# A change to a kernel

A Trainium2 kernel in Tile for eight cores. Each change is traced through the code before it is run; then its result is given, and at the end why.

## The inputs

From the reference program:

~~~python
kernel_name = 'mk_seq_postln_d1_jaxref_r4_28171b'
~~~

The reference program's inputs, by name, type and shape, before any split over the cores:

~~~text
L0_attn_x: bfloat16 [8, 512, 512]
L0_attn_W: bfloat16 [512, 512]
L0_attn_target_W: bfloat16 [512, 512]
L0_attn_delta_W: bfloat16 [512, 512]
L0_ffn_W_syn: bfloat16 [2048, 512]
L0_ffn_b_syn: bfloat16 [2048]
L0_ffn_W_out: bfloat16 [512, 2048]
L0_ffn_b_out: bfloat16 [512]
L0_ffn_gamma: bfloat16 [512]
L0_ffn_beta: bfloat16 [512]
~~~

## The kernel

This version passes the check below. Lines that stand in the diff are not repeated here, as marked.

~~~python
from concourse import mybir
import concourse.bass as bass
from concourse.masks import make_identity
ALU = mybir.AluOpType
AF = mybir.ActivationFunctionType
AX = mybir.AxisListType
ET = mybir.EngineType
f16 = mybir.dt.float16
# ... lines 9 to 14 stand in the diff
LT_INIT = -(NSYN - CENTER)
EPS = 1e-5
ZQ = 1.2965
SLOPE = 1.0 / 352.6
SPAN = 64.0
def input_shard_spec():
    r = ("core_a", "core_b", "hbm")
    return {
        "L0_attn_x": (r, None, None),
        "L0_attn_W": (r, None),
        "L0_attn_delta_W": (r, None),
        "L0_ffn_W_syn": (r, None),
        "L0_ffn_W_out": (None, r),
    }
class Plan:
    LAT = 0.13
    def __init__(self):
        self.ops = []
        self.writer = {}
        self.readers = {}
    def add(self, eng, dur, fn, r=(), w=(), pri=0.0, after=0.0):
        i = len(self.ops)
        deps = set()
        for k in r:
            if k in self.writer:
                deps.add(self.writer[k])
            self.readers.setdefault(k, []).append(i)
        for k in w:
            if k in self.writer:
                deps.add(self.writer[k])
            deps.update(self.readers.get(k, ()))
            self.writer[k] = i
            self.readers[k] = []
        deps.discard(i)
# ... lines 49 to 87 stand in the diff
    x, W, dW = ins["L0_attn_x"], ins["L0_attn_W"], ins["L0_attn_delta_W"]
    Wsyn, Wout = ins["L0_ffn_W_syn"], ins["L0_ffn_W_out"]
    bsyn, bout = ins["L0_ffn_b_syn"], ins["L0_ffn_b_out"]
    gamma, beta = ins["L0_ffn_gamma"], ins["L0_ffn_beta"]
    out = outs[0]
    P = Plan()
    add = P.add
    with (
        tc.tile_pool(name="cst", bufs=1) as cst,
        tc.tile_pool(name="ps", bufs=1, space=bass.MemoryType.PSUM) as psp,
    ):
        def sb(name, shape, dt):
            return cst.tile(shape, dt, name=name)
        totS = sb("totS", [128, 8, 2], f32)
        totO = sb("totO", [128, 8, 2], f32)
        ST = sb("ST", [128, 8, 4, 64], f16)
        WS = [sb(f"WS{j}", [128, 8, 4, 128], f16) for j in range(2)]
        WO = sb("WO", [128, 8, 2, 512], f16)
        og = [sb(f"og{t}", [128, 8, 512], bf16) for t in range(4)]
        fl4 = lambda a: a[:].rearrange("p r a b -> p r (a b)")
        shared = [totS[:], totO[:], fl4(ST), fl4(WS[0]), fl4(WS[1]), fl4(WO)] + [o[:] for o in og]
        sname = ["totS", "totO", "ST", "WS0", "WS1", "WO", "og0", "og1", "og2", "og3"]
        pzb = [psp.tile([128, 2, 512], f32, name=f"pz{i}") for i in range(2)]
        ptb = [psp.tile([128, 1024], f16, name=f"pt{i}") for i in range(2)]
        pob = [psp.tile([128, 512], f32, name=f"po{i}") for i in range(2)]
        with (
            tc.manual_schedule(),
            tc.collective(replica_groups=ALL, shared_outs=shared, sems=10) as cc,
        ):
            sems = list(cc.sems)
            def gather(i, src, skey, us, pri):
                def f():
                    inc = cc.remote_dma_broadcast_einops(shared[i], src, remote_sem=sems[i], repeat="R p f -> S p R f")
# ... lines 121 to 159 stand in the diff
            partO = sb("partO", [128, 2], f32)
            add(DVE, 0.6, lambda: V.tensor_reduce(partS[:, 0:1], ws[:, 0, :], AX.X, ALU.add, apply_absolute_value=True), r=["ws"], w=["partSa"], pri=-30)
# ... lines 162 to 168 stand in the diff
                    for k in range(4):
                        PE.transpose(wsT[:, (j * 4 + k) * 128:(j * 4 + k + 1) * 128], ws[:, j, k * 128:(k + 1) * 128], idb[:])
            add(PEE, 0.85, tr_ws, r=["ws", "idb"], w=["pz0"], pri=-29)
            wsum = sb("wsum", [64, 512], f16)
            add(DVE, 0.34, lambda: V.tensor_tensor(wsum[:], wa[:], wd[:], ALU.add), r=["wa", "wd"], w=["wsum"], pri=-29)
            stl = sb("stl", [128, 256], f16)
            def tr_w():
                for k in range(4):
                    PE.transpose(ptb[0][:, k * 64:(k + 1) * 64], wsum[:, k * 128:(k + 1) * 128], idh[0:64, 0:64])
            add(PEE, 0.4, tr_w, r=["wsum", "idh"], w=["pt0"], pri=-28)
            add(ACT, 0.3, lambda: S.copy(stl[:], ptb[0][:, 0:256]), r=["pt0"], w=["stl"], pri=-28)
            gather(2, stl[:], "stl", 1.46, -28)
            add(DVE, 0.6, lambda: V.tensor_reduce(partO[:, 0:1], wo[:, 0:2, :], AX.XY, ALU.add, apply_absolute_value=True), r=["wo"], w=["partOa"], pri=-27)
# ... lines 182 to 204 stand in the diff
                    V.tensor_scalar(nth[:], sm[:], -0.5 * inv, -0.5e-8, ALU.mult, ALU.add)
                    V.tensor_scalar(sc[:], sm[:], inv, None, ALU.mult)
                add(DVE, 0.21, f, r=["sm" + nm], w=["sc" + nm], pri=pri)
                return th, nth, sc
            def quantise(src, skey, n, nm, sk, sck, pri):
                th, nth, sc = sk
                neg, pos, q = (sb(a + nm, [128, n], f16) for a in ("neg", "pos", "q"))
                d = 0.45 if n == 512 else 0.72
                add(DVE, d, lambda: V.tensor_scalar(neg[:], src, nth[:], sc[:], ALU.is_lt, ALU.mult), r=[skey, sck], w=["neg" + nm], pri=pri)
                add(DVE, d, lambda: V.tensor_scalar(pos[:], src, th[:], sc[:], ALU.is_gt, ALU.mult), r=[skey, sck], w=["pos" + nm], pri=pri)
                add(DVE, d * 0.8, lambda: V.tensor_tensor(q[:], pos[:], neg[:], ALU.subtract), r=["neg" + nm, "pos" + nm], w=["q" + nm], pri=pri)
                return q
            scS = scales(totS, "totS", "S", -26)
            qs = []
            for j in range(2):
                q = quantise(wsT[:, j * 512:(j + 1) * 512], "pz0", 512, f"s{j}", scS, "scS", -26 + 0.1 * j)
                qs.append(q)
                gather(3 + j, q[:], f"qs{j}", 2.92, -26)
            woT = psp_bf(pzb[1], bf16)
            def tr_wo():
                for k in range(4):
                    for j in range(2):
                        PE.transpose(woT[:, j * 512 + k * 128:j * 512 + (k + 1) * 128], wo[:, k, j * 128:(j + 1) * 128], idb[:])
            add(PEE, 0.85, tr_wo, r=["wo", "idb"], w=["pz1"], pri=-25)
            scO = scales(totO, "totO", "O", -24)
            q = quantise(woT[:, :], "pz1", 1024, "o", scO, "scO", -24)
            gather(5, q[:], "qo", 5.83, -24)
            sqa = sb("sqa", [128, 3], f32)
# ... lines 233 to 260 stand in the diff
                add(DVE, 0.13, lambda: V.tensor_scalar(nm[:], mv[:, 0:1], rs[:], -1.0, ALU.mult, ALU.mult), r=[kmv, krs], w=[knm], pri=pri - 0.01)
                return nm, knm
# ... lines 263 to 277 stand in the diff
                pk = f"pt{t % 2}"
                def tr1(t=t):
                    for k in range(4):
                        PE.transpose(ptb[t % 2][:, k * 128:(k + 1) * 128], x1[t][:, k * 128:(k + 1) * 128], idh[:])
                add(PEE, 0.28, tr1, r=[f"x1_{t}", "idh"], w=[pk], pri=pri)
                add(DVE, 0.33, lambda t=t: V.tensor_copy(x1T[t][:].rearrange("p k n -> p (k n)"), ptb[t % 2][:, 0:512]), r=[pk], w=[f"x1T_{t}"], pri=pri)
                add(POOL, 1.1, lambda t=t: G.tensor_tensor(xb[t][:], x1[t][:], bet[:], ALU.add), r=[f"x1_{t}", "bet"], w=[f"xb_{t}"], pri=5 + t)
            grp = lambda ap: ap.rearrange("p (g f) -> p g f", f=2)
            zb = [sb(f"z{t}", [128, NSYN], f16) for t in range(4)]
            mb = [sb(f"m{t}", [128, NSYN], f16) for t in range(4)]
            hTb = [sb(f"hT{i}", [128, 16, 128], f16) for i in range(2)]
            zs_all = []
# ... lines 290 to 311 stand in the diff
                zs, kzs = zs_all[t]
                zm, kzm = small()
                add(DVE, 0.07, lambda zm=zm, zs=zs: V.tensor_tensor(zm[:], zs[:, 0:1], zs[:, 1:2], ALU.add), r=[kzs + "0", kzs + "1"], w=[kzm], pri=pri - 0.5)
                st, kst = small((128, 6))
                add(DVE, 0.13, lambda st=st, zm=zm: V.tensor_scalar(st[:, 2:3], zm[:], 1.0 / NSYN, k1[:], ALU.mult, ALU.add), r=[kzm, "k1"], w=[kst + "t"], pri=pri - 0.5)
                def count(s, ks, on_act, pri=pri, z=z, msk=msk, zr=zr, mk=mk):
                    if on_act:
                        raw, kraw = small()
                        add(ACT, 2.0, lambda: S.activation(junk[:], z[:], AF.Sign, scale=-1.0, bias=s[:, 2:3], accum_out=raw[:]), r=zr + [ks + "t"], w=[kraw], pri=pri)
# ... lines 321 to 327 stand in the diff
                        add(DVE, 0.13, lambda ns=ns, st=st: V.scalar_tensor_tensor(ns[:, 2:3], st[:, 3:4], kk2[:, 2:3], st[:, 2:3], ALU.mult, ALU.add), r=[kst + "t", kst + "e", "k1"], w=[kns + "t"], pri=pri - 0.5)
                        def bracket(st=st):
                            V.tensor_tensor(st[:, 0:2], st[:, 2:4], kk2[:, 0:2], ALU.add)
                            V.tensor_tensor(st[:, 4:6], st[:, 2:4], kk2[:, 0:2], ALU.subtract)
                        add(DVE, 0.14, bracket, r=[kst + "t", kst + "e", "k1"], w=[kst + "b"], pri=pri - 0.2)
                    up, kup = small((128, 1), i32)
                    spri = pri - 0.5 if it > 0 else pri - 0.2
                    add(DVE, 0.07, lambda up=up, st=st: V.tensor_scalar(up[:], st[:, 3:4], 0.0, None, ALU.is_lt), r=[kst + "e"], w=[kup], pri=spri)
                    dst = grp(ns[:])[:, 0:3:2, :]
                    add(DVE, 0.07, lambda dst=dst, st=st: V.tensor_copy(dst, grp(st[:, 0:4])), r=[kst + "t", kst + "e", kst + "b"], w=[kns + "b"], pri=spri + 0.01)
                    add(DVE, 0.075, lambda dst=dst, st=st, up=up: V.copy_predicated(dst, up[:].unsqueeze(2).broadcast_to([128, 2, 2]), grp(st[:, 2:6])), r=[kst + "t", kst + "e", kst + "b", kup], w=[kns + "b"], pri=spri)
                    if it > 0:
                        df, kdf = small((128, 2))
                        rc, krc = small()
                        u, ku = small()
                        add(DVE, 0.07, lambda df=df, ns=ns: V.tensor_tensor(df[:], ns[:, 0:2], ns[:, 4:6], ALU.subtract), r=[kns + "b"], w=[kdf], pri=spri)
                        add(DVE, 0.075, lambda rc=rc, df=df: V.reciprocal(rc[:], df[:, 1:2]), r=[kdf], w=[krc], pri=spri)
                        add(DVE, 0.13, lambda u=u, df=df, rc=rc, ns=ns: V.scalar_tensor_tensor(u[:], df[:, 0:1], rc[:], ns[:, 1:2], ALU.mult, ALU.mult), r=[kdf, krc, kns + "b"], w=[ku], pri=spri)
                        add(DVE, 0.07, lambda ns=ns, u=u: V.tensor_tensor(ns[:, 2:3], ns[:, 0:1], u[:], ALU.subtract), r=[kns + "b", ku], w=[kns + "t"], pri=spri)
                    if it == 3:
                        e2, ke2 = small((128, 2))
                        inw, kin = small((128, 2), i32)
                        ev = grp(ns[:])[:, 0:3:2, 1]
                        add(DVE, 0.07, lambda e2=e2, ev=ev: V.tensor_tensor(e2[:], ev, ev, ALU.mult), r=[kns + "b"], w=[ke2], pri=spri + 0.01)
                        add(DVE, 0.07, lambda e2=e2, inw=inw: V.tensor_scalar(inw[:], e2[:], 16.0, None, ALU.is_le), r=[ke2], w=[kin], pri=spri + 0.01)
# ... lines 353 to 399 stand in the diff
                ob = sb(f"ob{t}", [128, 512], bf16)
                add(DVE, 0.32, lambda ob=ob, r2=r2, mv=mv, rs=rs: V.tensor_scalar(ob[:], r2[:], mv[:, 0:1], rs[:], ALU.subtract, ALU.mult), r=[kr, kmv, krs], w=[f"ob{t}"], pri=lp)
# ... lines 402 to 408 stand in the diff
        ap = ap.rearrange("p a b -> p (a b)")
    return ap.bitcast(dt)[:, 0:1024]
~~~

## The check

Each version is built for the chip and then run in the instruction-level simulator with its race detector on. The run must end, and the outputs must be finite and agree with the reference within bounds. A version can fail by a data race, a semaphore race, a deadlock, NaN or inf, wrong values, a read of memory that it has not written, or a refusal by the build. The simulator fills memory that was never written with NaN and refuses most reads of bytes that still belong to an earlier tile. Tile gives a tile its slot at its first write; tiles of one tag take their slots in the order in which the code first writes them, while other ready work may be reordered; a deadlock over slots is found when the kernel is built. The race detector takes semaphore waits and drains, with what follows from them, as order. Queue order serves between TensorE's matmuls and transposes, except in the row-tile case below; on another engine it does not order a compute instruction's write after an earlier compute instruction's read, whatever the distance. It also counts as data races, when nothing orders them, two engines on one PSUM bank and 32-partition quadrant, reads included; two matmuls from different row tiles of one tiling mode into one bank and quadrant; and two Pool instructions in which different Q7 cores both read or both write the same 16 partitions, the cores being counted from each operand's start partition. A wait on an engine's compute instruction covers its earlier compute instructions. Most reads of SBUF or PSUM bytes last written under another tensor's name are refused, padding included.

## Change 1, to the kernel above

~~~diff
--- before.py
+++ after.py
@@ -9,6 +9,7 @@
 bf16 = mybir.dt.bfloat16
 f32 = mybir.dt.float32
 i32 = mybir.dt.int32
+i16 = mybir.dt.int16
 ALL = [list(range(8))]
 NSYN = 2048
 CENTER = 199.5
@@ -49,39 +50,56 @@
         self.ops.append(dict(eng=eng, dur=dur, fn=fn, deps=deps, pri=pri, after=after))
     def order(self):
         n = len(self.ops)
-        done = [None] * n
-        start = [None] * n
-        free = {}
-        left = set(range(n))
-        seq = []
-        while left:
-            cand = []
-            for i in left:
-                o = self.ops[i]
-                if any(done[d] is None for d in o["deps"]):
-                    continue
-                rdy = max([done[d] + self.LAT for d in o["deps"]], default=0.0)
-                cand.append((max(rdy, free.get(o["eng"], 0.0)), o["pri"], i))
-            t = min(c[0] for c in cand)
-            eng = self.ops[min(cand)[2]]["eng"]
-            best = min((c[1], c[0], c[2]) for c in cand if self.ops[c[2]]["eng"] == eng and c[0] <= t + 0.05)
-            i = best[2]
+        done, start, need = [None] * n, [None] * n, [0] * n
+        users = [[] for _ in range(n)]
+        ready = {}
+        for i, o in enumerate(self.ops):
+            need[i] = len(o["deps"])
+            for d in o["deps"]:
+                users[d].append(i)
+            if not need[i]:
+                ready[i] = 0.0
+        free, seq = {}, []
+        while ready:
+            best = None
+            t = 1e30
+            at = {}
+            for i, rdy in ready.items():
+                at[i] = max(rdy, free.get(self.ops[i]["eng"], 0.0))
+                key = (at[i], self.ops[i]["pri"], i)
+                if best is None or key < best:
+                    best = key
+            t, eng = best[0], self.ops[best[2]]["eng"]
+            _, s, i = min((self.ops[c]["pri"], at[c], c) for c in ready if self.ops[c]["eng"] == eng and at[c] <= t + 0.05)
             o = self.ops[i]
-            s = best[1]
-            free[o["eng"]] = s + o["dur"]
-            done[i] = s + o["dur"] + o["after"]
-            start[i] = s
-            left.remove(i)
+            free[eng] = s + o["dur"]
+            done[i], start[i] = s + o["dur"] + o["after"], s
+            del ready[i]
             seq.append(i)
-        self.start, self.done, self.free = start, done, free
+            for u in users[i]:
+                need[u] -= 1
+                if not need[u]:
+                    ready[u] = max(done[d] + self.LAT for d in self.ops[u]["deps"])
+        self.start, self.done, self.seq = start, done, seq
         return seq
-    def emit(self):
-        for i in self.order():
-            if self.ops[i]["fn"] is not None:
-                self.ops[i]["fn"]()
+    def emit(self, fill):
+        seq = self.order()
+        last = 0.0
+        for i in seq:
+            o = self.ops[i]
+            if o["eng"] == PEE:
+                fill(last, self.start[i], i)
+                last = self.start[i] + o["dur"]
+            if o["fn"] is not None:
+                o["fn"]()
 DVE, ACT, POOL, PEE, SP = "DVE", "ACT", "POOL", "PE", "SP"
 MM = 0.263
 TR = 0.066
+CFG = dict(
+    priA=[-15, -14, -2.75, -2.55], priC=[-3, -2.9, -2.8, -2.7, -2.6, -2.5, -2.4, -2.3], priZ=[-3, -2.9, -2.8, -2.7, -2.6, -2.5, -2.4, -2.3],
+    pri=[0.0, 1.0, 2.0, 3.0], cnt=["DDDDD", "ADDDD", "AADDD", "AAADD"], y=[DVE] * 4,
+    hid=[(DVE, DVE)] * 4, ev=[(ACT, ACT)] * 4, ln=[ACT, ACT, ACT, DVE], fix=0.3,
+)
 def kernel(tc, ins, outs):
     nc = tc.nc
     V, S, G, PE = nc.vector, nc.scalar, nc.gpsimd, nc.tensor
@@ -121,39 +139,44 @@
                     cc.wait_inc(sems[i], inc, acquire=[shared[i]])
                 add(POOL, 0.06, f, r=[skey], w=["trig" + sname[i]], pri=pri, after=0.7)
                 add("DMA", us, None, r=["trig" + sname[i]], w=[sname[i]], pri=pri, after=1.3)
-            def load(name, shape, dt, src, us, pri, view=None):
-                t = sb(name, shape, dt)
-                dst = t[:] if view is None else view(t)
-                add(SP, 0.06, lambda: nc.sync.dma_start(out=dst, in_=src), w=["ld" + name], pri=pri, after=0.9)
+            def load(name, shape, dt, src, us, pri, view=None, eng=SP, r=()):
+                t = sb(name, shape, dt) if shape else None
+                dst = t[:] if view is None else (view(t) if shape else view)
+                q = nc.sync if eng == SP else nc.scalar
+                late = ["partSb"] if eng == ACT else []
+                add(eng, 0.06, lambda: q.dma_start(out=dst, in_=src), r=late + list(r), w=["ld" + name], pri=pri, after=1.0)
                 add("DMA", us, None, r=["ld" + name], w=[name], pri=pri, after=0.9)
                 return t
+            wa = load("wa", [64, 512], bf16, W[:, :], 0.2, -30.3)
+            wd = load("wd", [64, 512], bf16, dW[:, :], 0.2, -30.2)
             ws = load("ws", [128, 2, 512], bf16, Wsyn[:, :].rearrange("(j p) d -> p j d", p=128), 0.8, -30)
-            wa = load("wa", [64, 512], bf16, W[:, :], 0.2, -29.9)
-            wd = load("wd", [64, 512], bf16, dW[:, :], 0.2, -29.8)
-            wo = load("wo", [128, 4, 256], bf16, Wout[:, :].rearrange("(k p) n -> p k n", p=128), 0.8, -29.7)
-            xs = load("xs", [128, 4, 512], bf16, x[0, :, :].rearrange("(t p) i -> p t i", p=128), 1.6, -29.6)
-            bsr = load("bsr", [1, 8, 2, 128], bf16, bsyn[:].unsqueeze(0), 0.02, -29.5, lambda t: t[:].rearrange("o r j p -> o (r j p)"))
-            bor = load("bor", [1, 512], bf16, bout[:].unsqueeze(0), 0.02, -29.4)
-            bsq = load("bsq", [128, 16], bf16, bsyn[:].rearrange("(p f) -> p f", p=128), 0.06, -29.3)
-            gam = load("gam", [128, 512], bf16, gamma[:].unsqueeze(0).broadcast_to([128, 512]), 0.4, -29.2)
-            bet = load("bet", [128, 512], bf16, beta[:].unsqueeze(0).broadcast_to([128, 512]), 0.4, -29.1)
+            xs = sb("xs", [128, 4, 512], bf16)
+            xv = x[0, :, :].rearrange("(t p) i -> p t i", p=128)
+            load("xs0", None, None, xv[:, 0:2, :], 0.8, -29.9, xs[:, 0:2, :])
+            load("xs1", None, None, xv[:, 2:4, :], 0.8, -29.8, xs[:, 2:4, :], ACT)
+            bsr = load("bsr", [1, 8, 2, 128], bf16, bsyn[:].unsqueeze(0), 0.02, -29.7, lambda t: t[:].rearrange("o r j p -> o (r j p)"))
+            wo = load("wo", [128, 4, 256], bf16, Wout[:, :].rearrange("(k p) n -> p k n", p=128), 0.8, -29.7, None, ACT)
+            bsq = load("bsq", [128, 16], bf16, bsyn[:].rearrange("(p f) -> p f", p=128), 0.06, -29.6, None, ACT)
+            bor = load("bor", [1, 512], bf16, bout[:].unsqueeze(0), 0.02, -20, None, ACT)
+            gam = load("gam", [128, 512], bf16, gamma[:].unsqueeze(0).broadcast_to([128, 512]), 0.4, 3, None, SP, ["trigWO"])
+            bet = load("bet", [128, 512], bf16, beta[:].unsqueeze(0).broadcast_to([128, 512]), 0.4, 3, None, SP, ["trigWO"])
             idh = sb("idh", [128, 128], f16)
             idb = sb("idb", [128, 128], bf16)
             ones1 = sb("ones1", [1, 128], bf16)
             onesf = sb("onesf", [128, 128], f32)
-            epst = sb("epst", [128, 1], f32)
             iot = sb("iot", [128, 8], f32)
+            dz = sb("dz", [128, 512], f16)
+            add(DVE, 0.25, lambda: V.memset(dz[:], 0.0), w=["dz"], pri=-60)
             kk2 = sb("kk2", [128, 3], f32)
             add(ACT, 1.3, lambda: S.preload_act_table_set("sqrt_and_others"), pri=-50)
             add(POOL, 1.6, lambda: make_identity(nc, idh[:]), w=["idh"], pri=-50)
             def consts():
                 V.memset(onesf[:], 1.0)
                 V.memset(ones1[:], 1.0)
-                V.memset(epst[:], EPS)
                 V.memset(kk2[:, 1:2], -SPAN)
                 for k in range(8):
                     V.memset(iot[:, k:k + 1], k - 3.5)
-            add(DVE, 0.9, consts, w=["ones1", "onesf", "epst", "iot", "kk2c"], pri=-50)
+            add(DVE, 0.9, consts, w=["ones1", "onesf", "iot", "kk2c"], pri=-50)
             add(DVE, 0.11, lambda: V.tensor_copy(idb[:], idh[:]), r=["idh"], w=["idb"], pri=-40)
             junk = sb("junk", [128, 2048], f16)
             partS = sb("partS", [128, 2], f32)
@@ -162,7 +185,6 @@
             add(ACT, 0.62, lambda: S.activation(junk[:, 0:512], ws[:, 1, :], AF.Abs, accum_out=partS[:, 1:2]), r=["ws"], w=["partSb"], pri=-30)
             add(POOL, 0.0, None, r=["partSa", "partSb"], w=["partS"], pri=-30)
             gather(0, partS[:], "partS", 0.03, -30)
-            wsT = pzb[0][:].bitcast(bf16)[:, 0, :].rearrange("p (j k n) -> p j k n", j=2, k=4) if False else None
             wsT = psp_bf(pzb[0], bf16)
             def tr_ws():
                 for j in range(2):
@@ -182,23 +204,23 @@
             add(ACT, 0.62, lambda: S.activation(junk[:, 0:512], wo[:, 2:4, :].rearrange("p k n -> p (k n)"), AF.Abs, accum_out=partO[:, 1:2]), r=["wo"], w=["partOb"], pri=-27)
             add(POOL, 0.0, None, r=["partOa", "partOb"], w=["partO"], pri=-27)
             gather(1, partO[:], "partO", 0.03, -27)
-            xT = sb("xT", [128, 4, 512], bf16)
+            xT = sb("xT", [128, 4, 4, 128], bf16)
             for h in range(2):
                 pk = f"pt{1 - h}"
                 pb = psp_bf(ptb[1 - h], bf16)
                 def tr_x(h=h, pb=pb):
-                    for kk in range(2):
-                        for t in range(4):
-                            k = 2 * h + kk
-                            PE.transpose(pb[:, (kk * 4 + t) * 128:(kk * 4 + t + 1) * 128], xs[:, t, k * 128:(k + 1) * 128], idb[:])
-                add(PEE, 0.6, tr_x, r=["xs", "idb"], w=[pk], pri=-20)
-                add(ACT, 0.9, lambda h=h, pb=pb: S.copy(xT[:, 2 * h:2 * h + 2, :].rearrange("p k t -> p (k t)"), pb[:, :]), r=[pk], w=[f"xT{h}"], pri=-20)
+                    for tt in range(2):
+                        for k in range(4):
+                            PE.transpose(pb[:, (tt * 4 + k) * 128:(tt * 4 + k + 1) * 128], xs[:, 2 * h + tt, k * 128:(k + 1) * 128], idb[:])
+                add(PEE, 0.6, tr_x, r=[f"xs{h}", "idb"], w=[pk], pri=-20)
+                add(ACT, 0.9, lambda h=h, pb=pb: S.copy(xT[:, 2 * h:2 * h + 2, :, :].rearrange("p t k n -> p (t k n)"), pb[:, :]), r=[pk], w=[f"xT{h}"], pri=-20)
             def scales(tot, tkey, nm, pri):
-                ps = pob[0] if nm == "S" else pob[1]
-                pkey = "po0" if nm == "S" else "po1"
-                add(PEE, 0.14, lambda: PE.matmul(ps[:, 0:16], lhsT=onesf[:], rhs=tot[:].rearrange("p r f -> p (r f)"), start=True, stop=True), r=[tkey, "onesf"], w=[pkey], pri=pri)
+                c0 = 0 if nm == "S" else 16
+                ps = pzb[1][:, 1, c0:c0 + 16]
+                pkey = "pz1" + nm
+                add(PEE, 0.14, lambda: PE.matmul(ps, lhsT=onesf[:], rhs=tot[:].rearrange("p r f -> p (r f)"), start=True, stop=True), r=[tkey, "onesf"], w=[pkey], pri=pri)
                 sm, th, nth, sc = (sb(a + nm, [128, 1], f32) for a in ("sm", "th", "nth", "sc"))
-                add(DVE, 0.08, lambda: V.tensor_reduce(sm[:], ps[:, 0:16], AX.X, ALU.add), r=[pkey], w=["sm" + nm], pri=pri)
+                add(DVE, 0.08, lambda: V.tensor_reduce(sm[:], ps, AX.X, ALU.add), r=[pkey], w=["sm" + nm], pri=pri)
                 inv = 1.0 / (NSYN * 512)
                 def f():
                     V.tensor_scalar(th[:], sm[:], 0.5 * inv, 0.5e-8, ALU.mult, ALU.add)
@@ -233,28 +255,28 @@
             add(ACT, 0.62, lambda: S.activation(junk[:, 0:512], qs[0][:], AF.Square, scale=1.0 / 16.0, accum_out=sqa[:, 0:1]), r=["qs0"], w=["sq0"], pri=-5)
             add(ACT, 0.62, lambda: S.activation(junk[:, 0:512], qs[1][:], AF.Square, scale=1.0 / 16.0, accum_out=sqa[:, 1:2]), r=["qs1"], w=["sq1"], pri=-5)
             add(ACT, 0.3, lambda: S.activation(junk[:, 0:16], bsq[:], AF.Square, scale=1.0 / (NSYN ** 0.5), accum_out=sqa[:, 2:3]), r=["bsq"], w=["sq2"], pri=-5)
-            add(PEE, 0.1, lambda: PE.matmul(pob[0][:, 0:3], lhsT=onesf[:], rhs=sqa[:], start=True, stop=True), r=["sq0", "sq1", "sq2", "onesf"], w=["po0"], pri=-5)
+            add(PEE, 0.1, lambda: PE.matmul(pzb[1][:, 1, 32:35], lhsT=onesf[:], rhs=sqa[:], start=True, stop=True), r=["sq0", "sq1", "sq2", "onesf"], w=["pz1V"], pri=-5)
             var0, sig, k1 = (sb(a, [128, 1], f32) for a in ("var0", "sig", "k1"))
-            add(DVE, 0.08, lambda: V.tensor_reduce(var0[:], pob[0][:, 0:3], AX.X, ALU.add), r=["po0"], w=["var0"], pri=-5)
-            add(ACT, 0.1, lambda: S.activation(sig[:], var0[:], AF.Sqrt), r=["var0"], w=["sig"], pri=-5)
+            add(DVE, 0.08, lambda: V.tensor_reduce(var0[:], pzb[1][:, 1, 32:35], AX.X, ALU.add), r=["pz1V"], w=["var0"], pri=-5)
+            add(POOL, 0.1, lambda: G.tensor_scalar(sig[:], var0[:], 0.5, None, ALU.pow), r=["var0"], w=["sig"], pri=-5)
             def kconst():
                 V.tensor_scalar(k1[:], sig[:], ZQ, None, ALU.mult)
                 V.tensor_scalar(kk2[:, 0:1], sig[:], -SPAN * SLOPE, None, ALU.mult)
                 V.tensor_scalar(kk2[:, 2:3], sig[:], -SLOPE, None, ALU.mult)
             add(DVE, 0.21, kconst, r=["sig", "kk2c"], w=["k1"], pri=-5)
             uid = [0]
+            fcur, fcand = sb("fcur", [128, 1], i16), sb("fcand", [128, 1], i16)
+            fcnt = sb("fcnt", [128, 1], f32)
             def small(shape=(128, 1), dt=f32):
                 uid[0] += 1
                 return sb(f"sm_{uid[0]}", list(shape), dt), f"sm_{uid[0]}"
             def ln_stats(src, skey, pri):
                 st, kst = small((128, 6))
                 mv, kmv = small((128, 2))
-                sd, ksd = small()
                 rs, krs = small()
                 add(DVE, 0.6, lambda: V.bn_stats(st[:], src), r=[skey], w=[kst], pri=pri)
                 add(DVE, 0.075, lambda: V.bn_aggr(mv[:], st[:]), r=[kst], w=[kmv], pri=pri - 0.01)
-                add(ACT, 0.19, lambda: S.activation(sd[:], mv[:, 1:2], AF.Sqrt, bias=epst[:]), r=[kmv, "epst"], w=[ksd], pri=pri - 0.01)
-                add(DVE, 0.075, lambda: V.reciprocal(rs[:], sd[:]), r=[ksd], w=[krs], pri=pri - 0.01)
+                add(POOL, 0.1, lambda: G.tensor_scalar(rs[:], mv[:, 1:2], EPS, -0.5, ALU.add, ALU.pow), r=[kmv], w=[krs], pri=pri - 0.01)
                 return mv, kmv, rs, krs
             def neg_mean(mv, kmv, rs, krs, pri):
                 nm, knm = small()
@@ -263,15 +285,16 @@
             x1 = [sb(f"x1_{t}", [128, 512], f16) for t in range(4)]
             xb = [sb(f"xb_{t}", [128, 512], f16) for t in range(4)]
             x1T = [sb(f"x1T_{t}", [128, 4, 128], f16) for t in range(4)]
+            phase = {}
             for t in range(4):
-                pri = -15 + t
+                pri = CFG["priA"][t]
                 y, yk = pob[t % 2], f"po{t % 2}"
                 def mmA(t=t, y=y):
-                    tok = slice(t * 128, (t + 1) * 128)
                     for k in range(4):
-                        PE.matmul(y[:], lhsT=xT[:, k, tok], rhs=ST[:, :, k, :], start=(k == 0), stop=False)
-                        PE.matmul(y[:, k * 128:(k + 1) * 128], lhsT=xT[:, k, tok], rhs=idb[:], start=False, stop=(k == 3))
-                add(PEE, 2.1, mmA, r=["xT0", "xT1", "ST", "idb"], w=[yk], pri=pri)
+                        PE.matmul(y[:], lhsT=xT[:, t, k, :], rhs=ST[:, :, k, :], start=(k == 0), stop=False)
+                        PE.matmul(y[:, k * 128:(k + 1) * 128], lhsT=xT[:, t, k, :], rhs=idb[:], start=False, stop=(k == 3))
+                add(PEE, 4 * MM + 4 * TR, mmA, r=[f"xT{t // 2}", "ST", "idb"], w=[yk], pri=pri)
+                phase[len(P.ops) - 1] = 1
                 mv, kmv, rs, krs = ln_stats(y[:], yk, pri)
                 nm, knm = neg_mean(mv, kmv, rs, krs, pri)
                 add(ACT, 0.66, lambda t=t, y=y, rs=rs, nm=nm: S.activation(x1[t][:], y[:], AF.Identity, scale=rs[:], bias=nm[:]), r=[yk, krs, knm], w=[f"x1_{t}"], pri=pri)
@@ -290,22 +313,27 @@
             for t in range(4):
                 zs, kzs = small((128, 2))
                 zs_all.append((zs, kzs))
-            order = [(0, 0), (1, 0), (0, 1), (1, 1), (2, 0), (2, 1), (3, 0), (3, 1)]
+            order = [(0, 0), (0, 1), (1, 0), (1, 1), (2, 0), (2, 1), (3, 0), (3, 1)]
             for n, (t, j) in enumerate(order):
-                pk = f"pz{n % 2}"
-                pb = pzb[n % 2]
-                def mmC(t=t, j=j, pb=pb):
+                i = n % 2
+                pk = [f"pz{i}a", f"pz{i}b"] + ([] if n > 1 else ["pz0"] if n == 0 else ["pz1", "pz1S", "pz1O", "pz1V"])
+                pb = pzb[i]
+                def mmB(t=t, j=j, pb=pb):
                     for b in range(2):
                         PE.matmul(pb[:, b, :], lhsT=ones1[:], rhs=bsr[:, 4 * b:4 * b + 4, j, :], start=True, stop=False)
+                def mmC(t=t, j=j, pb=pb):
                     for k in range(4):
                         for b in range(2):
                             PE.matmul(pb[:, b, :], lhsT=x1T[t][:, k, :], rhs=WS[j][:, 4 * b:4 * b + 4, k, :], start=False, stop=(k == 3))
-                add(PEE, 10 * MM, mmC, r=[f"x1T_{t}", f"WS{j}", "bsr", "ones1"], w=[pk], pri=-3 + 0.1 * n)
+                pri = CFG["priC"][n]
+                add(PEE, 2 * MM, mmB, r=["bsr", "ones1"], w=pk, pri=pri)
+                phase[len(P.ops) - 1] = 1
+                add(PEE, 8 * MM, mmC, r=[f"x1T_{t}", f"WS{j}"], w=pk, pri=pri)
+                phase[len(P.ops) - 1] = 1
                 zs, kzs = zs_all[t]
-                add(ACT, 1.0, lambda t=t, j=j, pb=pb, zs=zs: S.activation(zb[t][:, j * 1024:(j + 1) * 1024], pb[:].rearrange("p b n -> p (b n)"), AF.Copy, accum_out=zs[:, j:j + 1]), r=[pk], w=[f"z{t}_{j}", kzs + str(j)], pri=-3 + 0.1 * n)
-            act_rounds = [(), (0,), (0, 1), (0, 1, 2)]
+                add(ACT, 1.0, lambda t=t, j=j, pb=pb, zs=zs: S.activation(zb[t][:, j * 1024:(j + 1) * 1024], pb[:].rearrange("p b n -> p (b n)"), AF.Copy, accum_out=zs[:, j:j + 1]), r=pk, w=[f"z{t}_{j}", kzs + str(j)], pri=CFG["priZ"][n])
             for t in range(4):
-                pri = float(t)
+                pri = CFG["pri"][t]
                 z, msk = zb[t], mb[t]
                 zr = [f"z{t}_0", f"z{t}_1"]
                 mk = f"m{t}"
@@ -321,7 +349,7 @@
                         add(DVE, 0.07, lambda: V.tensor_scalar(s[:, 3:4], raw[:], 0.5, LT_INIT + NSYN / 2, ALU.mult, ALU.add), r=[kraw], w=[ks + "e"], pri=pri - 0.5)
                     else:
                         add(DVE, 1.2, lambda: V.tensor_scalar(msk[:], z[:], s[:, 2:3], LT_INIT, ALU.is_lt, ALU.add, accum_out=s[:, 3:4]), r=zr + [ks + "t"], w=[ks + "e", mk], pri=pri)
-                count(st, kst, 0 in act_rounds[t])
+                count(st, kst, CFG["cnt"][t][0] == "A")
                 for it in range(4):
                     ns, kns = small((128, 6))
                     if it == 0:
@@ -353,47 +381,67 @@
                         add(DVE, 0.075, lambda ns=ns, inw=inw: V.copy_predicated(ns[:, 2:3], inw[:, 0:1], ns[:, 0:1]), r=[kin, kns + "b"], w=[kns + "t"], pri=spri)
                         add(DVE, 0.075, lambda ns=ns, inw=inw: V.copy_predicated(ns[:, 2:3], inw[:, 1:2], ns[:, 4:5]), r=[kin, kns + "b"], w=[kns + "t"], pri=spri)
                     st, kst = ns, kns
-                    count(st, kst, it + 1 in act_rounds[t])
-                last = t == 3
+                    count(st, kst, CFG["cnt"][t][it + 1] == "A")
                 cand, kcand = small((128, 8))
                 T, kT = small()
                 cj, kcj = small((128, 8))
-                add(DVE, 1.14, lambda z=z, msk=msk: V.tensor_tensor(msk[:], z[:], msk[:], ALU.mult), r=zr, w=[mk], pri=pri)
+                okr, kok = small()
+                flg, kflg = small((1, 1), i32)
+                add(DVE, 0.07, lambda okr=okr, st=st: V.tensor_tensor(okr[:], st[:, 3:4], st[:, 3:4], ALU.mult), r=[kst + "e"], w=[kok], pri=pri - 0.4)
+                add(DVE, 0.07, lambda okr=okr: V.tensor_scalar(okr[:], okr[:], 14.0, None, ALU.is_lt), r=[kok], w=[kok], pri=pri - 0.4)
+                add(PEE, 0.05, lambda okr=okr: PE.matmul(pob[1][0:1, 0:1], lhsT=okr[:], rhs=onesf[:, 0:1], start=True, stop=True), r=[kok, "onesf"], w=["po1"], pri=pri - 0.5)
+                add(DVE, 0.07, lambda flg=flg: V.tensor_scalar(flg[:], pob[1][0:1, 0:1], 127.5, None, ALU.is_lt), r=["po1"], w=[kflg], pri=pri - 0.4)
+                ye, he = CFG["y"][t], CFG["hid"][t]
+                add(ye, 1.14 if ye == DVE else 4.0, lambda z=z, msk=msk, ye=ye: (V if ye == DVE else G).tensor_tensor(msk[:], z[:], msk[:], ALU.mult), r=zr, w=[mk], pri=pri)
                 add(DVE, 2.2, lambda cand=cand, msk=msk: V.max(cand[:], msk[:]), r=[mk], w=[kcand], pri=pri)
                 add(DVE, 0.14, lambda cj=cj, st=st, cand=cand, T=T: V.scalar_tensor_tensor(cj[:], iot[:], st[:, 3:4], cand[:], ALU.is_equal, ALU.mult, accum_out=T[:]), r=["iot", kst + "e", kcand], w=[kT], pri=pri - 0.5)
+                def repair(z=z, msk=msk, T=T, flg=flg):
+                    rv = V.value_load(flg[0:1, 0:1], min_val=0, max_val=1)
+                    for case in tc.Switch({ET.DVE: rv}, 2):
+                        if case == 1:
+                            V.memset(fcur[:], 0)
+                            for b in range(14, -1, -1):
+                                V.tensor_scalar(fcand[:], fcur[:], 1 << b, None, ALU.add)
+                                V.tensor_copy(T[:], fcand[:].bitcast(f16))
+                                V.tensor_scalar(msk[:], z[:], T[:], 0.0, ALU.is_ge, ALU.add, accum_out=fcnt[:])
+                                V.tensor_scalar(fcnt[:], fcnt[:], 203.5, float(1 << b), ALU.is_gt, ALU.mult)
+                                V.tensor_tensor(fcur[:], fcur[:], fcnt[:], ALU.add)
+                            V.tensor_copy(T[:], fcur[:].bitcast(f16))
+                add(DVE, CFG["fix"], repair, r=[kT, kflg], w=[kT, mk], pri=pri - 0.5)
                 add(DVE, 0.66, lambda z=z, msk=msk, T=T: V.tensor_scalar(msk[:], z[:], T[:], None, ALU.is_ge), r=zr + [kT], w=[mk], pri=pri - 0.3)
-                if last:
-                    add(DVE, 1.14, lambda z=z, msk=msk: V.tensor_tensor(msk[:], z[:], msk[:], ALU.mult), r=zr, w=[mk], pri=pri - 0.3)
-                else:
-                    add(POOL, 4.0, lambda z=z, msk=msk: G.tensor_tensor(msk[:], z[:], msk[:], ALU.mult), r=zr, w=[mk], pri=pri)
                 hT, kh = hTb[t % 2], f"hT{t % 2}"
+                o, ok = pzb[t // 2][:, t % 2, :], f"pz{t // 2}" + "ab"[t % 2]
                 for h in range(2):
+                    eng = he[h]
+                    hs = slice(h * 1024, (h + 1) * 1024)
+                    add(eng, 0.57 if eng == DVE else 2.0, lambda z=z, msk=msk, eng=eng, hs=hs: (V if eng == DVE else G).tensor_tensor(msk[:, hs], z[:, hs], msk[:, hs], ALU.mult), r=zr + [mk], w=[mk + str(h)], pri=pri - 0.3)
                     def trh(h=h, msk=msk):
                         for c in range(8):
                             PE.transpose(ptb[h][:, c * 128:(c + 1) * 128], msk[:, (h * 8 + c) * 128:(h * 8 + c + 1) * 128], idh[:])
-                    add(PEE, 8 * TR, trh, r=[mk, "idh"], w=[f"pt{h}"], pri=pri - 0.5)
-                    add(ACT, 0.9, lambda h=h, hT=hT: S.copy(hT[:, h * 8:(h + 1) * 8, :].rearrange("p c n -> p (c n)"), ptb[h][:]), r=[f"pt{h}"], w=[kh + str(h)], pri=pri - 0.5)
-                o, ok = pob[t % 2], f"po{t % 2}"
+                    add(PEE, 8 * TR, trh, r=[mk + str(h), "idh"], w=[f"pt{h}"], pri=pri - 0.5)
+                    ee = CFG["ev"][t][h]
+                    add(ee, 0.9 if ee == ACT else 0.6, lambda h=h, hT=hT, ee=ee: (S.copy if ee == ACT else V.tensor_copy)(hT[:, h * 8:(h + 1) * 8, :].rearrange("p c n -> p (c n)"), ptb[h][:]), r=[f"pt{h}"], w=[kh + str(h)], pri=pri - 0.5)
+                def mmD0(o=o, t=t):
+                    PE.matmul(o, lhsT=ones1[:], rhs=bor[:], start=True, stop=False)
+                    for k in range(4):
+                        PE.matmul(o[:, k * 128:(k + 1) * 128], lhsT=x1T[t][:, k, :], rhs=idh[:], start=False, stop=False)
                 def mmD(h, o=o, hT=hT, t=t):
-                    if h == 0:
-                        PE.matmul(o[:], lhsT=ones1[:], rhs=bor[:], start=True, stop=False)
-                        for k in range(4):
-                            PE.matmul(o[:, k * 128:(k + 1) * 128], lhsT=x1T[t][:, k, :], rhs=idh[:], start=False, stop=False)
                     for c in range(8 * h, 8 * h + 8):
-                        PE.matmul(o[:], lhsT=hT[:, c, :], rhs=WO[:, c % 8, c // 8, :], start=False, stop=(c == 15))
-                add(PEE, 9 * MM + 4 * TR, lambda mmD=mmD: mmD(0), r=[kh + "0", "WO", "bor", f"x1T_{t}", "idh", "ones1"], w=[ok], pri=pri - 0.5)
+                        PE.matmul(o, lhsT=hT[:, c, :], rhs=WO[:, c % 8, c // 8, :], start=False, stop=(c == 15))
+                add(PEE, MM + 4 * TR, mmD0, r=["bor", f"x1T_{t}", "idh", "ones1"], w=[ok], pri=pri - 0.6)
+                add(PEE, 8 * MM, lambda mmD=mmD: mmD(0), r=[kh + "0", "WO"], w=[ok], pri=pri - 0.5)
                 add(PEE, 8 * MM, lambda mmD=mmD: mmD(1), r=[kh + "1", "WO"], w=[ok], pri=pri - 0.5)
                 lp = pri - 0.4
-                mv, kmv, rs, krs = ln_stats(o[:], ok, lp)
+                mv, kmv, rs, krs = ln_stats(o, ok, lp)
                 g2, kg = sb(f"g2_{t}", [128, 512], f16), f"g2_{t}"
                 r2, kr = sb(f"r2_{t}", [128, 512], f16), f"r2_{t}"
-                if last:
-                    add(DVE, 0.7, lambda g2=g2, o=o, mv=mv: V.scalar_tensor_tensor(g2[:], o[:], mv[:, 0:1], gam[:], ALU.subtract, ALU.mult), r=[ok, kmv, "gam"], w=[kg], pri=lp)
+                if CFG["ln"][t] == DVE:
+                    add(DVE, 0.7, lambda g2=g2, o=o, mv=mv: V.scalar_tensor_tensor(g2[:], o, mv[:, 0:1], gam[:], ALU.subtract, ALU.mult), r=[ok, kmv, "gam"], w=[kg], pri=lp)
                     add(DVE, 0.66, lambda r2=r2, g2=g2, rs=rs, t=t: V.scalar_tensor_tensor(r2[:], g2[:], rs[:], xb[t][:], ALU.mult, ALU.add), r=[kg, krs, f"xb_{t}"], w=[kr], pri=lp)
                 else:
                     nm, knm = neg_mean(mv, kmv, rs, krs, lp)
                     w2, kw = sb(f"w2_{t}", [128, 512], f16), f"w2_{t}"
-                    add(ACT, 0.66, lambda w2=w2, o=o, rs=rs, nm=nm: S.activation(w2[:], o[:], AF.Identity, scale=rs[:], bias=nm[:]), r=[ok, krs, knm], w=[kw], pri=lp)
+                    add(ACT, 0.66, lambda w2=w2, o=o, rs=rs, nm=nm: S.activation(w2[:], o, AF.Identity, scale=rs[:], bias=nm[:]), r=[ok, krs, knm], w=[kw], pri=lp)
                     add(POOL, 1.1, lambda g2=g2, w2=w2: G.tensor_tensor(g2[:], w2[:], gam[:], ALU.mult), r=[kw, "gam"], w=[kg], pri=pri - 0.5)
                     add(POOL, 1.1, lambda r2=r2, g2=g2, t=t: G.tensor_tensor(r2[:], g2[:], xb[t][:], ALU.add), r=[kg, f"xb_{t}"], w=[kr], pri=pri - 0.5)
                 mv, kmv, rs, krs = ln_stats(r2[:], kr, lp)
@@ -402,7 +450,18 @@
                 gather(6 + t, ob[:], f"ob{t}", 2.92, pri - 0.6)
                 add(SP, 0.06, lambda t=t: nc.sync.dma_start(out=out[:, t * 128:(t + 1) * 128, :].rearrange("r p d -> p r d"), in_=og[t][:]), r=[f"og{t}"], w=[f"st{t}"], pri=pri, after=0.9)
                 add("DMA", 3.15, None, r=[f"st{t}"], w=[f"out{t}"], pri=pri, after=0.9)
-            P.emit()
+            seen = [0]
+            def fill(a, b, i):
+                seen[0] += i in phase
+                if 0 < seen[0] < len(phase):
+                    return
+                early = seen[0] == 0
+                d = 0.213 if early and a < 6 else 0.14
+                n = int((0.85 if early else 0.6) * (b - a) / d) if b - a > 0.4 else 0
+                dst = pzb[0][:, 1, 0:256] if early else pob[0][:, 0:256]
+                for _ in range(min(n, 200)):
+                    PE.matmul(dst, lhsT=dz[:, 0:128], rhs=dz[:, 0:256], start=True, stop=True)
+            P.emit(fill)
 def psp_bf(tile, dt):
     ap = tile[:]
     if len(ap.shape) == 3:
~~~

### Trace

1. The hunks in order:
- `i16` is added.
- `order` is rewritten with `need`/`users`/`ready`; `emit` takes `fill`; `CFG` is new.
- `load` gains `eng` and `r`. `xs` is loaded in two halves; ACT issues some loads. `gam` and `bet` name `trigWO`. `epst` goes, `dz` arrives.
- `xT` becomes `[128, t, k, 128]`. The scale sums and the variance sum move to `pzb[1][:, 1, 0:35]`.
- `Sqrt` on ACT becomes `ALU.pow` on Pool.
- Stage C is split into `mmB`/`mmC`, with tile order (0,0),(0,1),(1,0)...
- A flag matmul in `pob[1]` and a `tc.Switch` repair are added.
- The hidden multiply is done in halves. Stage D's output moves to `pzb[t // 2][:, t % 2, :]`.
- `fill` adds dummy matmuls into `pzb[0]` bank 1, later into `pob[0]`.

2. Does the new `order` emit every op after its deps? `need[i] = len(o["deps"])`, and `deps` is a set, so each predecessor counts once and `users[d]` holds i once. An op enters `ready` only when `need[u]` reaches 0, so it is appended after all of them. Deps point only to lower indices, so there is no cycle. The sequence is complete and topological.

3. Loads. For `xs0`, `shape` is None and `view` is the AP `xs[:, 0:2, :]`, so `dst = view`. The key is "xs0", and `tr_x` h=0 reads `xs{h}` and slices t = 0, 1; h=1 reads t = 2, 3. These match the halves.
   The ACT loads read "partSb" before anyone writes that key. They therefore get no dep, and the later `partSb` activation waits for them as for readers. It is an inverted order, but is it a cycle? The ACT loads depend on nothing that `partSb` gives, so no.
   Likewise `gam` and `bet` read "trigWO" before its writer exists: gather 5 then follows their issue. There is no cycle either.

4. `xT`: `tr_x` puts token block tt, chunk k at `(tt * 4 + k) * 128`; the copy goes to `xT[:, 2h:2h+2]` flattened as (t k n). For t=3, k=2 that is h=1, tt=1, offset 768, read back as `xT[:, 3, 2, :]`. `mmA` waits on `xT{t // 2}`, which is xT1 for t=3. Closed.

5. Small sums in `pzb[1]` bank 1. `woT` is `psp_bf(pzb[1], bf16)`, the first 1024 bf16, 2048 bytes, exactly bank 0. Sums S, O and V take columns 0-15, 16-31 and 32-34 of bank 1, each one matmul with `start=True, stop=True`. A later one clears the bits of the bank but not the data, and no open group is there.
   Could DVE read S while PE writes O in the same bank? The keys "pz1S" and "pz1O" differ, so the plan does not order them, but both lie in one tile, and Tile serialises same-bank pairs of two engines within a tensor. `mmB` for n=1 takes `["pz1", "pz1S", "pz1O", "pz1V"]` in `w`, so it follows every reader.

6. Pool `pow`: `sig` and `rs` have SBUF inputs and outputs, fp32 [128,1], so GpSimd's lack of PSUM access is not touched: `mv` and `var0` are SBUF. `(var + EPS) ** -0.5` equals the old sqrt and reciprocal; var0 is a sum of squares. The Trainium skill does not say whether Pool takes `pow`; the operands themselves are legal. All uses of `epst` that print are gone.

7. Stage C accumulation. n=0: `mmB` starts both banks of `pzb[0]`, then `mmC` adds 8 matmuls with the last k stopping. Can a third matmul clear the bits between them? Every keyed user of `pzb[0]` in stages C and D conflicts on pz0a/pz0b, and n=0 also takes "pz0", the key of `wsT` and its readers. n=2 uses `pzb[0]` again, after the z copy of n=0. n=7 uses `pzb[1]`. The pairs (t,j) all occur once, and `j` picks both `bsr` and `WS[j]`, so the new order changes no value.

8. `fill` is unkeyed, so it needs care. It runs before each PE op. While `seen[0] == 0` it writes `pzb[0][:, 1, 0:256]`. `wsT` sits in bank 0, so a `first_mm` here does not touch it, as the Trainium skill's page on PSUM confines clearing to the 2 KiB bank. The first phase op raises `seen` to 1 before the test, so `0 < seen[0] < len(phase)` returns, and until `seen` reaches `len(phase)` no fill falls between `mmB` and `mmC`. `phase` has 4 + 16 = 20 entries.
   At the twentieth the late branch writes `pob[0]`. Its users are `mmA` t=0 and t=2; their readers `bn_stats` and the Identity activation precede `x1_2`, `x1T_2`, and `mmC` for t=2. If the last phase op is not t=2's, all phase ops up to it are still already emitted; if it is, its own deps were emitted first. Hence those readers were traced earlier and Tile orders the write after them. Nothing in stage D uses `pob[0]` now.

9. Is `dz` written before it is read? Its memset has pri -60 and no deps; at time 0 it is the minimum key of all candidates, so it is emitted first. The fill reads columns 0-255 of 512, all written.

10. Stage D bank: t=0 `pzb[0]` bank 0 (pz0a), t=1 bank 1 (pz0b), t=2 and 3 in `pzb[1]`. `mmD0` starts each, then both `mmD` parts accumulate, key `ok` in order. All `mmC` adds come first, so `mmD0` t=0 follows n=6's evacuation. The flag matmul lies in `pob[1]`, another bank, after `mmA` t=3's readers by "po1".

11. Flag. `okr` is e² < 14. Good residues are half-integers from -3.5 to 3.5, largest square 12.25; 4.5² is 20.25. Matmul [128,1]ᵀ by [128,1] gives one count in partition 0; `is_lt 127.5` gives 1 if any token failed. fp32 to PSUM, DVE to an i32 [1,1] in SBUF: legal.

12. Repair. e = k - 3.5 selects candidate k: e = -3.5 means 203 at or above the threshold, and candidate 0 is the 204th. The search accepts a bit when the count of z ≥ T exceeds 203.5, so it also finds the 204th value. Bits run from 14 (2.0) down to 0; sums stay at or below 32767, exact in fp32. Candidate 0x7c00 is inf and would need 204 such z, so NaN patterns are not reached for finite z of ordinary size. Is a negative 204th value lost? The top tenth of z sits near +1.3 sigma, so no.
   `accum_out=fcnt` is fp32, with init 0.0 in the place where `count` passes `LT_INIT`.

13. Order around the Switch. Its op reads kT and kflg and writes kT and mk, so it follows `V.max` and precedes the final `is_ge`. Only DVE instructions stand inside, and `rv` is loaded on DVE. No other engine's wait or collective is inside, so cores that branch differently do not diverge in traffic. `fcur`, `fcand` and `fcnt` are written before read in the taken case, and unread otherwise. T and the used mask are valid in both cases.

14. Hidden halves: writes `mk + "0"` and `mk + "1"` read `mk` from `is_ge`; `trh` h reads columns h*1024 on, the written half. All `hid`, `y` are DVE and `ev` ACT. `cnt` strings end in D, so `msk` comes from the last count. `hTb` is rotated as before.

15. Weighing: no step gave a fault. The riskiest new access is the unkeyed `fill` write, closed by `if 0 < seen[0] < len(phase): return`, with the Switch inside a manual schedule as the remaining builder unknown. The forecast is that the version passes.

Verdict before the run: it passes the check (chance of passing: 77 in 100).

### Result

The version was refused by the build.

~~~text
AssertionError: tensor_scalar on nc.gpsimd: op0=add and op1=pow must each be one of bypass, add, subtract, mult, max, min, is_equal, is_gt, is_ge, is_le, is_lt, the Pool engine's TENSOR_SCALAR op set (neuron-cc: NCC_IXCG966 "Instruction engine check failed (Pool)"; a bit-vector op pair is a Vector-engine-only form there, NCC_IBIR766). not_equal and the bit-vector ops run on nc.vector.tensor_scalar; divide, pow, mod and abs_max on neither engine's tensor_scalar
~~~

## Why change 1 failed

Another version passed the same check. Against the failing version:

~~~diff
--- before.py
+++ after.py
@@ -165,6 +165,7 @@
             ones1 = sb("ones1", [1, 128], bf16)
             onesf = sb("onesf", [128, 128], f32)
             iot = sb("iot", [128, 8], f32)
+            epst = sb("epst", [128, 1], f32)
             dz = sb("dz", [128, 512], f16)
             add(DVE, 0.25, lambda: V.memset(dz[:], 0.0), w=["dz"], pri=-60)
             kk2 = sb("kk2", [128, 3], f32)
@@ -172,11 +173,12 @@
             add(POOL, 1.6, lambda: make_identity(nc, idh[:]), w=["idh"], pri=-50)
             def consts():
                 V.memset(onesf[:], 1.0)
+                V.memset(epst[:], EPS)
                 V.memset(ones1[:], 1.0)
                 V.memset(kk2[:, 1:2], -SPAN)
                 for k in range(8):
                     V.memset(iot[:, k:k + 1], k - 3.5)
-            add(DVE, 0.9, consts, w=["ones1", "onesf", "iot", "kk2c"], pri=-50)
+            add(DVE, 0.9, consts, w=["ones1", "onesf", "epst", "iot", "kk2c"], pri=-50)
             add(DVE, 0.11, lambda: V.tensor_copy(idb[:], idh[:]), r=["idh"], w=["idb"], pri=-40)
             junk = sb("junk", [128, 2048], f16)
             partS = sb("partS", [128, 2], f32)
@@ -258,7 +260,7 @@
             add(PEE, 0.1, lambda: PE.matmul(pzb[1][:, 1, 32:35], lhsT=onesf[:], rhs=sqa[:], start=True, stop=True), r=["sq0", "sq1", "sq2", "onesf"], w=["pz1V"], pri=-5)
             var0, sig, k1 = (sb(a, [128, 1], f32) for a in ("var0", "sig", "k1"))
             add(DVE, 0.08, lambda: V.tensor_reduce(var0[:], pzb[1][:, 1, 32:35], AX.X, ALU.add), r=["pz1V"], w=["var0"], pri=-5)
-            add(POOL, 0.1, lambda: G.tensor_scalar(sig[:], var0[:], 0.5, None, ALU.pow), r=["var0"], w=["sig"], pri=-5)
+            add(ACT, 0.1, lambda: S.activation(sig[:], var0[:], AF.Sqrt), r=["var0"], w=["sig"], pri=-5)
             def kconst():
                 V.tensor_scalar(k1[:], sig[:], ZQ, None, ALU.mult)
                 V.tensor_scalar(kk2[:, 0:1], sig[:], -SPAN * SLOPE, None, ALU.mult)
@@ -276,7 +278,9 @@
                 rs, krs = small()
                 add(DVE, 0.6, lambda: V.bn_stats(st[:], src), r=[skey], w=[kst], pri=pri)
                 add(DVE, 0.075, lambda: V.bn_aggr(mv[:], st[:]), r=[kst], w=[kmv], pri=pri - 0.01)
-                add(POOL, 0.1, lambda: G.tensor_scalar(rs[:], mv[:, 1:2], EPS, -0.5, ALU.add, ALU.pow), r=[kmv], w=[krs], pri=pri - 0.01)
+                sd, ksd = small()
+                add(ACT, 0.19, lambda: S.activation(sd[:], mv[:, 1:2], AF.Sqrt, bias=epst[:]), r=[kmv, "epst"], w=[ksd], pri=pri - 0.01)
+                add(DVE, 0.075, lambda: V.reciprocal(rs[:], sd[:]), r=[ksd], w=[krs], pri=pri - 0.01)
                 return mv, kmv, rs, krs
             def neg_mean(mv, kmv, rs, krs, pri):
                 nm, knm = small()
~~~

The change moves the layer-norm square root (on ScalarE) with its reciprocal (on VectorE), and the sigma root (on ScalarE), to Pool. `ln_stats` now issues `G.tensor_scalar(rs[:], mv[:, 1:2], EPS, -0.5, ALU.add, ALU.pow)`, and sigma uses `G.tensor_scalar(sig[:], var0[:], 0.5, None, ALU.pow)`.

The deciding rule comes from the message: on `nc.gpsimd` both ops of a `tensor_scalar` must come from a list of eleven, and `pow` is not in it. The message adds that `pow` runs on neither engine's `tensor_scalar`.

The quoted pair `op0=add and op1=pow` is that of the `ln_stats` line, so the assertion fired when the emitted plan reached a layer-norm call. The sigma line has `pow` as its only op and breaks the same rule; the build stopped before reporting it, so its own refusal is not run.

The repair replaces both lines. Sigma returns to `S.activation(sig[:], var0[:], AF.Sqrt)`. The layer norm returns to `AF.Sqrt` with `bias=epst[:]`, followed by `V.reciprocal`. Because that bias is read again, `epst` is allocated, set with `V.memset(epst[:], EPS)` and listed in the `w` of `consts`. This cures the fault: no Pool `pow` remains in those lines, and the same value is computed by instructions that the original passing kernel used.

On a chip. The build refuses this version, so no program exists and nothing reaches a chip.

The trace in hindsight. Step 6 went wrong. It looked at `ALU.pow` on Pool, said the Trainium skill does not say whether Pool takes it, and then wrote "the operands themselves are legal" and moved on. Shape, dtype and memory were checked; the op was left open and treated as harmless. Step 15 then named the Switch as the remaining builder unknown and omitted `pow`.

The warning was in the diff: `ALU.pow` appears in no unchanged printed line, and the original took these roots with `AF.Sqrt`. The exact op list is printed in the message, but the place was plain and should have carried the forecast.

Step 12's account of the search agrees with the printed code; whether any run took the repair arm is not shown. Step 7's pairing of `mmB` and `mmC`, and step 8's count of 4 + 16 = 20 phase entries, hold on recount.

To carry over. When a change moves an operation to another engine's `tensor_scalar`, check each ALU op against that engine's `tensor_scalar` op set as well as the operands; Pool's `tensor_scalar` refuses `pow`. An op whose legality stays open should weigh in the forecast.
